# A change to a kernel

A Trainium2 kernel in raw Bass. Each change is traced through the code before it is run; then its result is given, and at the end why.

## The inputs

From the reference program:

~~~python
kernel_name = 'mk_xattn_ffn_d2_seqx_r8_640e4c'
~~~

The reference program's inputs, by name, type and shape:

~~~text
x: float32 [2, 256, 512]
ctx_4096: float32 [2, 512, 512]
mask_1x1xSxS2_ff0: float32 [1, 1, 256, 512]
L0_xattn_x1_scale: float32 [1]
L0_xattn_x1_zp: float32 [1]
L0_xattn_x2_scale: float32 [1]
L0_xattn_x2_zp: float32 [1]
L0_ffn_w_gate: float32 [1376, 512]
L0_ffn_w_up: float32 [1376, 512]
L0_ffn_w_down: float32 [512, 1376]
L1_xattn_q_proj_w: float32 [4096, 512]
L1_xattn_k_proj_w: float32 [1024, 512]
L1_xattn_v_proj_w: float32 [1024, 512]
L1_xattn_o_proj_w: float32 [512, 4096]
L1_xattn_q_norm_w: float32 [128]
L1_xattn_k_norm_w: float32 [128]
L1_ffn_router_w: float32 [512, 16]
L1_ffn_router_b: float32 [16]
L1_ffn_router_bias: float32 [16]
L1_ffn_ew1: float32 [16, 512, 128]
L1_ffn_eb1: float32 [16, 128]
L1_ffn_ew2: float32 [16, 512, 128]
L1_ffn_eb2: float32 [16, 128]
L1_ffn_ew3: float32 [16, 128, 512]
L1_ffn_eb3: float32 [16, 512]
L1_ffn_sw1: float32 [512, 256]
L1_ffn_sb1: float32 [256]
L1_ffn_sw2: float32 [512, 256]
L1_ffn_sb2: float32 [256]
L1_ffn_sw3: float32 [256, 512]
L1_ffn_sb3: float32 [512]
~~~

## The kernel

This version passes the check below. Parts that the changes do not touch are left out, as marked.

~~~python
import concourse.bass as bass
from concourse import mybir
from contextlib import ExitStack
F32 = mybir.dt.float32
F16 = mybir.dt.float16
BF16 = mybir.dt.bfloat16
ALU = mybir.AluOpType
ACT = mybir.ActivationFunctionType
AX = mybir.AxisListType
P = 128
B, SQ, D = 2, 256, 512
SKV = 512
TOK, KV = B * SQ, B * SKV
NT = TOK // P
KD = D // P
MT = KV // P
F = 1376
FT = (F + P - 1) // P
QB = 32
NCH = 3 * FT
H, HK, DH = 32, 8, 128
R = H // HK
NE, NS, INTER = 16, 2, 128
EX = NE + NS
EPS = 1e-5
# ... lines 26 to 28 left out
SX = 16.0
SW = 64.0
SXW = SX * SW
SINT = 2.0 ** -8
SP = 1024.0
RAW = 3
WS = FT
SC = 4
class Chain:
    def __init__(self, eng, sem):
        self.eng, self.sem, self.n, self.k = eng, sem, 0, 0
# ... lines 40 to 43 left out
    def link(self, ins):
        self.eng.wait_ge(self.sem, self.mark(ins))
    def wait(self, value):
        self.eng.wait_ge(self.sem, value)
    def loop(self, lo, hi, per, body):
        base, k = self.n, self.k
        with self.eng.Fori(lo, hi) as i:
            self.n = base + (i - lo) * per
            body(i)
            assert self.k - k == per, (self.k - k, per)
        self.n = base + (hi - lo) * per
# ... lines 55 to 60 stand in the diff
        eng.wait_ge(*there)
    eng.wait_ge(sem, value)
def block_kernel(nc, x, ctx, ctx_t, quant_par, ident_in, ffn_w, kv_w, mask, norm_w, wq, wo,
                 router_w, router_b, moe_w, moe_b, moe_b3, tri_in, out):
    es = ExitStack()
    with es:
        arena = es.enter_context(nc.sbuf_tensor("arena", [P, 202 * 256], F32))
# ... lines 68 to 92 left out
        wf = [carve(104, (WS, D), F16), carve(115, (WS, D), F16)]
        kw_raw = carve(126, (KD, D))
        kw = [carve(134, (2, KD * D), F16), carve(142, (2, KD * D), F16)]
# ... lines 96 to 100 left out
        sq0 = carve(182, (2, D))
        kn0 = carve(186, (1, D))
# ... lines 103 to 111 left out
        sqa = carve(160, (1, D))
        qn = carve(162, (1, D))
# ... lines 114 to 116 left out
        me_raw = carve(172, (2, 3 * D))
        me = [carve(184, (2, 3 * D), F16), carve(190, (2, 3 * D), F16)]
# ... lines 119 to 135 left out
        def small(name, shape, dtype=F32):
            return es.enter_context(nc.sbuf_tensor(name, [P] + list(shape), dtype))
# ... lines 138 to 140 left out
        ones = small("ones", [P], BF16)
        nh = small("nh", [16])
        par = small("par", [4])
        pc = small("pc", [8])
        st6 = small("st6", [NT, 6])
        mv = small("mv", [NT, 2])
        ve = small("ve", [NT])
        rs = small("rs", [NT])
        rq = small("rq", [NT])
        rsum = small("rsum", [NT])
        mm2 = small("mm2", [2, FT])
        ext = small("ext", [2])
        row2 = small("row2", [4])
# ... lines 154 to 161 stand in the diff
        den = small("den", [R])
        rden = small("rden", [R])
        mb = small("mb", [2, EX])
        mbs = small("mbs", [2, EX])
        def one(v, i):
            return v[:, bass.ds(i, 1)].squeeze(1) if not isinstance(i, int) else v[:, i]
        def cols(v, a, n):
            return v[:, bass.ds(a, n)]
        ps = es.enter_context(nc.psum_tensor("ps", [P, 8, 512], F32))
        def bank(i):
            return one(ps, i)
        def quarters(v):
            return v.rearrange("p (a b) -> p a b", a=4)
# ... lines 175 to 181 left out
        in_me, in_mp, stored = sem("in_me"), sem("in_mp"), sem("stored")
        own_v, own_a, own_g = sem("own_v"), sem("own_a"), sem("own_g")
        const_g, const_v = sem("const_g"), sem("const_v")
# ... lines 185 to 192 left out
        k_ps, k_sq, k_ms, k_rs, k_nm, k_t, k_hi, k_lo = (sem("k_ps"), sem("k_sq"), sem("k_ms"), sem("k_rs"),
                                                         sem("k_nm"), sem("k_t"), sem("k_hi"), sem("k_lo"))
# ... lines 195 to 204 left out
        a_q, a_sq, a_ms, a_rs, a_qn, a_qt, a_qh, a_ql = (sem("a_q"), sem("a_sq"), sem("a_ms"), sem("a_rs"),
# ... lines 206 to 210 left out
                                                           sem("gates_ready"), sem("g_t"), sem("g_c"))
        b3_ps, b3_x = sem("b3_ps"), sem("b3_x")
        m_sc, m_hi, m_lo, m_h, m_sg, m_u, m_v, m_hh, m_hl, m_y, m_x = (
# ... lines 214 to 219 stand in the diff
            for t, s in ((par, quant_par), (ident, ident_in), (nw, norm_w)):
                sp.dma_start(t[:, :], s).then_inc(in_par, 16)
            sp.dma_start(ctx_raw, ctx).then_inc(in_ctx, 16)
            sp.dma_start(ctx_t_raw, ctx_t).then_inc(in_ctt, 16)
            def sp_wait(s, value):
                wait_apart(sp, s, value, (in_x, 16))
            def ring(n):
                if not isinstance(n, int) or n >= 1:
                    sp_wait(in_raw, n * 16)
                if not isinstance(n, int) or n >= RAW:
                    sp_wait(w_deq, n - RAW + 1)
                sp.dma_start(one(raw, n % RAW), one(ffn_w, n)).then_inc(in_raw, 16)
            def kw_load(c):
                if c >= 1:
                    sp.wait_ge(kw_lo, c)
                sp.dma_start(kw_raw, kv_w[c]).then_inc(in_kw, 16)
# ... lines 236 to 243 left out
            sp.wait_ge(v_ps, 2 * MT)
            sp.dma_start(aq_raw[:, 0], wq[0]).then_inc(in_aq, 16)
            sp.dma_start(ao_raw[:, 0], wo[0]).then_inc(in_ao, 16)
            sp.wait_ge(d_ps, NT)
            sp.dma_start(mk, mask).then_inc(in_mask, 16)
            sp.dma_start(mb[:, :, :], moe_b).then_inc(in_mp, 16)
            def attention_weights(g):
                sp_wait(aw_lo, g * 8 - 4)
                sp.dma_start(aq_raw[:, 0], wq[bass.ds(g, 1)].squeeze(0)).then_inc(in_aq, 16)
                sp_wait(aw_lo, g * 8)
                sp.dma_start(ao_raw[:, 0], wo[bass.ds(g, 1)].squeeze(0)).then_inc(in_ao, 16)
            plain_loop(sp, 1, HK, attention_weights)
            for e in range(2):
                if e >= 1:
                    sp.wait_ge(in_me, 16 * e)
                sp.dma_start(me_raw[:, e], moe_w[e]).then_inc(in_me, 16)
            sp.wait_ge(a_x, H // R * NT)
            sp.dma_start(b3[0:NE + 1, 0], moe_b3).then_inc(in_mp, 16)
            sp.dma_start(rw_raw, router_w).then_inc(in_mp, 16)
            sp.dma_start(rbb, router_b).then_inc(in_mp, 16)
# ... lines 264 to 272 stand in the diff
            sp.wait_ge(stored, 16 * NT)
        @block.gpsimd
        def _(g):
            own = Chain(g, own_g)
            g.memset(nh[:, :], -0.5).then_inc(const_g, 1)
            g.memset(ones[:, :], 1.0).then_inc(const_g, 1)
            g.wait_ge(const_g, 1)
            def rstd(k):
                g.wait_ge(var_ready, k + 1)
                g.tensor_tensor(rs[:, :], ve[:, :], nh[:, 0:NT], ALU.pow).then_inc(rstd_ready, 1)
            rstd(0)
            def kw_split(c):
                g.wait_ge(in_kw, 16 * (c + 1))
                v = kw_raw.rearrange("p a b -> p (a b)")
                if c >= 2:
                    g.wait_ge(k_ps, (c - 1) * MT)
                g.tensor_scalar(v, v, SW, 1.0, ALU.mult, ALU.mult).then_inc(kw_sc, 1)
                g.wait_ge(kw_hi, c + 1)
                g.tensor_tensor(kw[1][:, c % 2], v, kw[0][:, c % 2], ALU.subtract).then_inc(kw_lo, 1)
            kw_split(0)
            rstd(1)
# ... lines 294 to 304 stand in the diff
                s = one(dsi, n % SC).unsqueeze(2).broadcast_to([P, D // QB, QB])
                g.tensor_tensor(v, v, s, ALU.mult).then_inc(w_div, 1)
            def scale_back(n):
                g.wait_ge(w_rnd, n + 1)
                v = one(raw, n % RAW).rearrange("p (a b) -> p a b", b=QB)
                s = one(dsc, n % SC).unsqueeze(2).broadcast_to([P, D // QB, QB])
                if not isinstance(n, int) or n >= 1:
# ... lines 312 to 326 stand in the diff
            kw_split(2)
            def v_low(u):
                g.wait_ge(v_cp, u + 1)
                c, m = u // MT, u % MT
                g.tensor_tensor(cols(one(vv[1], m), c * D, D), one(vf, u % 2), cols(one(vv[0], m), c * D, D),
                                ALU.subtract).then_inc(v_lo, 1)
            kw_split(3)
            weights(2 * FT, NCH, v_low)
            plain_loop(g, FT, 2 * MT, v_low)
            rstd(2)
            def attention_split(g_, part, k):
                src = (aq_raw, ao_raw)[part][:, 0, k * D:(k + 1) * D]
                lo, hi = (cols(one(w, g_ % 2), k * D, D) for w in ((aq, ao)[part][1], (aq, ao)[part][0]))
                if k == 0:
                    wait_apart(g, (in_aq, in_ao)[part], (g_ + 1) * 16, (const_g, 2))
                g.tensor_scalar(src, src, SW, 1.0, ALU.mult, ALU.mult).then_inc(aw_sc, 1)
                g.wait_ge(aw_hi, g_ * 8 + part * 4 + k + 1)
                g.tensor_tensor(lo, src, hi, ALU.subtract).then_inc(aw_lo, 1)
            for part in range(2):
                for k in range(4):
# ... lines 347 to 361 stand in the diff
            q_pow(0)
            attention_step(0, 0)
            with g.Fori(0, HK - 1) as j:
                for s in range(1, 5):
# ... lines 366 to 387 stand in the diff
                return a.activation(out_, in_, ACT.Copy, scale=scale, bias=bias)
            a.wait_ge(in_ctt, 16)
            for k in range(KD):
                copy(ct[0][:, k], ctx_t_raw[:, k], SX).then_inc(ct_hi, 1)
            def kw_high(c):
                a.wait_ge(kw_sc, c + 1)
                copy(kw[0][:, c % 2], kw_raw.rearrange("p a b -> p (a b)")).then_inc(kw_hi, 1)
            kw_high(0)
            for k in range(KD):
                a.wait_ge(q1t_ps, k + 1)
                copy(q1t[:, k], bank(k).bitcast(BF16)[:, 0:TOK]).then_inc(q1t_ready, 1)
            kw_high(1)
            def hidden_high(n, scale):
                for k in range(KD):
                    a.wait_ge(xt_ps, KD * n + k + 1)
                    copy(xt[0][:, k], bank(k), scale).then_inc(xt_hi, 1)
            hidden_high(0, 1.0)
            def k_square(u):
                a.wait_ge(k_ps, u + 1)
                if not isinstance(u, int) or u >= 2:
                    a.wait_ge(k_ms, u - 1)
                a.activation(one(sq0, u % 2), bank(4 + u % 2), ACT.Square).then_inc(k_sq, 1)
            def k_high(u):
                a.wait_ge(k_t, u + 1)
                c, m = u // MT, u % MT
# ... lines 413 to 423 stand in the diff
                if reused:
                    a.wait_ge(f_ps, n - WS + 1)
                copy(one(wf[0], n % WS), bank(2), SW).then_inc(w_hi, 1)
            def tile_out(n, dst, scale):
                a.wait_ge(f_ps, n + 1)
                copy(one(dst, n % FT), bank(n % 2), scale).then_inc(f_cp, 1)
# ... lines 430 to 434 left out
            plain_loop(a, 0, FT - 1, up_turn)
            tile_out(FT - 1, up, sx4)
            def quantise(src, j, i, done):
                copy(one(src, i), one(src, i), aqp[:, j, 0:1], MAGIC).then_inc(done, 1)
# ... lines 439 to 448 left out
            def v_out(u):
# ... lines 450 to 454 left out
                copy(one(vf, u % 2), bank(4 + u % 2), 1.0 / SW).then_inc(v_cp, 1)
# ... lines 456 to 465 left out
            def gate_sigmoid(i):
# ... lines 467 to 469 left out
                copy(one(sig, i % 2), one(sig, i % 2), 65536.0, MAGIC).then_inc(s_y, 1)
# ... lines 471 to 488 left out
            def out_high(i):
                a.wait_ge(o_int, i + 1)
                copy(one(og[0], i), one(gate, i)).then_inc(o_hi, 1)
# ... lines 492 to 506 left out
            def q_square(u):
                a.wait_ge(a_q, u + 1)
                a.activation(sqa[:, 0], bank(4), ACT.Square).then_inc(a_sq, 1)
            def q_high(u):
                a.wait_ge(a_qt, u + 1)
                copy(qt[0], quarters(bank(5)), nws[:, 0:1]).then_inc(a_qh, 1)
            def o_high(u):
                a.wait_ge(a_o, u + 1)
                copy(ot[0], quarters(bank(6)), 1.0 / SP).then_inc(a_oh, 1)
            def attention_step(j, s):
                u = 4 * j + s
                for h in range(R):
# ... lines 519 to 522 left out
                                 accum_out=den[:, h:h + 1]).then_inc(a_e, 1)
                more = not isinstance(j, int) or u + 1 < HK * NT
                if more:
# ... lines 526 to 534 stand in the diff
                    copy(pt[0][:, :, h * P:(h + 1) * P], quarters(bank(h))).then_inc(a_ph, 1)
                if not isinstance(j, int):
                    for i in range(2):
                        attention_high(j + 1, (s - 1) // 2, 2 * ((s - 1) % 2) + i)
            q_square(0)
            q_high(0)
            attention_step(0, 0)
            with a.Fori(0, HK - 1) as j:
                for s in range(1, 5):
                    attention_step(j, s)
# ... lines 545 to 559 stand in the diff
                e, q = 2 * j + s, s % 2
                a.wait_ge(m_h, 2 * e + 1)
                if not isinstance(j, int) or e >= 2:
                    a.wait_ge(m_u, e - 1)
                a.activation(sg[:, q], bank(2 * q), ACT.Sigmoid, bias=mb[:, 0, bass.ds(e, 1)], scale=1.0 / SXW).then_inc(m_sg, 1)
                a.wait_ge(m_v, e + 1)
                if not isinstance(j, int) or e >= 2:
# ... lines 567 to 573 stand in the diff
                for s in range(2):
                    expert_step(j, s)
            expert_step(EX // 2 - 1, 0)
            expert_step(EX // 2 - 1, 1)
        @block.tensor
        def _(pe):
            def product(out_, lhs, rhs, first, last):
                pe.matmul(out_, lhs[0], rhs[0], start=first, stop=False)
                pe.matmul(out_, lhs[0], rhs[1], start=False, stop=False)
                return pe.matmul(out_, lhs[1], rhs[0], start=False, stop=last)
# ... lines 584 to 590 left out
            pe.wait_ge(const_g, 2)
# ... lines 592 to 608 left out
            def hidden_transposes(n):
                pe.wait_ge(xn_ready, n + 1)
                for k in range(KD):
                    for t in range(NT):
                        mm = pe.transpose(bank(k)[:, t * P:(t + 1) * P], xn[:, t, k * P:(k + 1) * P], ident[:, :])
# ... lines 614 to 623 stand in the diff
                pe.wait_ge(kw_lo, u // MT + 1)
                if not isinstance(u, int) or u >= 2:
                    pe.wait_ge(k_nm, u - 1)
                kv_product(u, bank(4 + u % 2)).then_inc(k_ps, 1)
            def k_transposes(u):
                pe.wait_ge(k_nm, u + 1)
                if not isinstance(u, int) or u >= 1:
                    pe.wait_ge(k_lo, u)
                for h in range(4):
                    mm = pe.transpose(bank(6)[:, h * P:(h + 1) * P], kn0[:, 0, h * P:(h + 1) * P], ident[:, :])
                mm.then_inc(k_t, 1)
# ... lines 635 to 645 stand in the diff
                if not isinstance(n, int) or n >= 1:
                    pe.wait_ge(w_lo, n)
                for k in range(4):
                    mm = pe.transpose(bank(2)[:, k * P:(k + 1) * P], deq[:, 0, k * P:(k + 1) * P],
                                      ident[:, :])
                mm.then_inc(w_t, 1)
            def tile(n):
# ... lines 653 to 660 stand in the diff
            weight_transposes(0)
            def tile_turn(n):
                weight_transposes(n + 1)
# ... lines 664 to 666 left out
            plain_loop(pe, 2, FT - 1, tile_turn)
# ... lines 668 to 670 left out
            plain_loop(pe, FT, 2 * FT - 1, tile_turn)
            tile(2 * FT - 1)
            spread(2)
            def v_unit(u):
                pe.wait_ge(kw_lo, u // MT + 3)
# ... lines 676 to 689 left out
            def down(i, first=False, last=False):
                pe.wait_ge(o_lo, i + 1)
                for t in range(NT):
                    lhs = [cols(one(h, i), t * P, P) for h in og]
# ... lines 694 to 701 left out
            def q_unit(j, s):
                u, par_ = 4 * j + s, (j + s // 4) % 2
# ... lines 704 to 727 left out
            def values(j, s):
# ... lines 729 to 732 left out
                for k in range(KD):
                    lhs = [cols(w[:, b * KD + k], grp * DH, DH) for w in vv]
                    mm = product(bank(6), lhs, [w[:, k] for w in pt], k == 0, k == KD - 1)
                mm.then_inc(a_o, 1)
            def p_transposes(u):
                for h in range(R):
                    pe.wait_ge(a_p, 4 * u + h + 1)
                    for k in range(KD):
                        mm = pe.transpose(bank(h)[:, k * P:(k + 1) * P], pr[:, h, k * P:(k + 1) * P], ident[:, :])
                    mm.then_inc(a_pt, 1)
            def project(j, s):
                u, par_ = 4 * j + s, (j + s // 4) % 2
# ... lines 745 to 749 left out
                for h in range(R):
                    rhs = [cols(one(w, par_), h * D, D) for w in ao]
                    mm = product(bank(7), [w[:, h] for w in ot], rhs, h == 0, h == R - 1)
                mm.then_inc(a_y, 1)
            def attention_step(j, s):
                u = 4 * j + s
                more = not isinstance(j, int) or u + 1 < HK * NT
                scores(j, s)
                if more:
# ... lines 759 to 767 stand in the diff
            q_unit(0, 0)
            q_transposes(0)
            attention_step(0, 0)
            with pe.Fori(0, HK - 1) as j:
                for s in range(1, 5):
                    attention_step(j, s)
            for s in range(1, 4):
                attention_step(HK - 1, s)
            values(HK - 1, 3)
            project(HK - 1, 3)
# ... lines 778 to 780 left out
            for t in range(NT):
                for k in range(KD):
                    for i in range(2):
                        for w in range(2):
                            mm = pe.matmul(bank(4)[:, t * NE:(t + 1) * NE], xt[i][:, k, t * P:(t + 1) * P], rw[w][:, k],
# ... lines 786 to 792 stand in the diff
                    for k in range(KD):
                        lhs = [w[:, q, i * D + k * P:i * D + (k + 1) * P] for w in me]
                        mm = product(bank(2 * q + i), lhs, [h[:, k] for h in xt], k == 0, k == KD - 1)
# ... lines 796 to 801 stand in the diff
                    product(bank(4 + t), [h[:, q, t * P:(t + 1) * P] for h in ht],
                            [w[:, q, 2 * D:3 * D] for w in me], True, True).then_inc(m_y, 1)
            hidden(0, 0)
            hidden(1, 1)
            pe.wait_ge(gates_ready, 1)
            for t in range(NT):
                mm = pe.transpose(bank(5)[0:NE + 1, t * P:(t + 1) * P], gts[:, t, 1:EX], ident[:, :])
# ... lines 809 to 821 left out
        def _(v):
            own = Chain(v, own_v)
            def tt(out_, x_, y_, op):
                return v.tensor_tensor(out_, x_, y_, op)
            def ts(out_, x_, s1, o1, s2=None, o2=ALU.bypass):
                return v.tensor_scalar(out_, x_, s1, s2, o1, o2)
# ... lines 828 to 846 left out
            def norm_var():
                ts(ve[:, :], mv[:, :, 1], EPS, ALU.add).then_inc(var_ready, 1)
# ... lines 849 to 865 left out
            ts(flat(q1), flat(xn), MAGIC + 128.0, ALU.subtract).then_inc(q1_ready, 1)
            own.link(ts(flat(ctx_raw), flat(ctx_raw), MAGIC, ALU.add, MAGIC, ALU.max))
            ts(flat(q2), flat(ctx_raw), MAGIC + 255.0, ALU.min, MAGIC + 128.0, ALU.subtract).then_inc(q2_ready, 1)
# ... lines 869 to 875 left out
            for k in range(KD):
                v.wait_ge(ct_hi, k + 1)
                stt(ct[1][:, k], ctx_t_raw[:, k], SX, ct[0][:, k], ALU.mult, ALU.subtract).then_inc(ct_lo, 1)
# ... lines 879 to 900 left out
            def parameters(k, n, factor):
                v.tensor_reduce(ext[:, :], mm2[:, :, 0:n], AX.X, ALU.max).then_inc(ext_ready, 1)
# ... lines 903 to 906 left out
                yinv, lo, hi, s, s4, inv, z = (aqp[:, k, i:i + 1] for i in range(7))
# ... lines 908 to 916 left out
                ts(hi, lo, QMAX, ALU.add).then_inc(par_ready, 1)
# ... lines 918 to 921 left out
            own.link(ts(flat(xn), flat(xn), aqp[:, 0, 0:1], ALU.mult, MAGIC, ALU.add))
            own.link(clip(flat(xn), 0))
            ts(flat(xn), flat(xn), MAGIC, ALU.subtract, SINT, ALU.mult).then_inc(xn_ready, 1)
            def hidden_low(n, scale):
                for k in range(KD):
                    v.wait_ge(xt_hi, KD * n + k + 1)
                    stt(xt[1][:, k], bank(k), scale, xt[0][:, k], ALU.mult, ALU.subtract).then_inc(xt_lo, 1)
# ... lines 929 to 954 stand in the diff
                s, i = one(dsc, n % SC), one(dsi, n % SC)
                src = one(raw, n % RAW).rearrange("p (a b) -> p a b", b=QB)
                own.link(v.tensor_reduce(s, src, AX.X, ALU.max, apply_absolute_value=True))
                own.link(ts(s, s, 1.0 / 7.0, ALU.mult, TINY, ALU.max))
                v.reciprocal(i, s).then_inc(w_inv, 1)
            def round_weights(n):
                v.wait_ge(w_div, n + 1)
                w = one(raw, n % RAW)
                own.link(ts(w, w, 7.0, ALU.min, -8.0, ALU.max))
                ts(w, w, MAGIC, ALU.add, MAGIC, ALU.subtract).then_inc(w_rnd, 1)
# ... lines 965 to 986 stand in the diff
                    extrema(one(src, n % FT), n % FT)
                return after
            weights(0, FT, after=tile_extrema(up), per=2)
            own.wait(own.n)
            parameters(1, FT, 1.0)
            def dequantise(dst, k, i, ready, done):
                v.wait_ge(ready, i + 1)
                own.link(clip(one(dst, i), k))
                ts(one(dst, i), one(dst, i), MAGIC, ALU.subtract, aqp[:, k, 3:4], ALU.mult).then_inc(done, 1)
# ... lines 996 to 1010 left out
            def gate_turn(i):
# ... lines 1012 to 1015 left out
                stt(gt_, sg_, MAGIC, gt_, ALU.subtract, ALU.mult).then_inc(gs_done, 1)
# ... lines 1017 to 1023 left out
            stt(gt_, sg_, MAGIC, gt_, ALU.subtract, ALU.mult).then_inc(gs_done, 1)
# ... lines 1025 to 1036 left out
            def out_int(i):
                v.wait_ge(o_y, i + 1)
                own.link(clip(one(gate, i), 4))
                ts(one(gate, i), one(gate, i), MAGIC, ALU.subtract, SINT, ALU.mult).then_inc(o_int, 1)
            def out_low(i):
                v.wait_ge(o_hi, i + 1)
                tt(one(og[1], i), one(gate, i), one(og[0], i), ALU.subtract).then_inc(o_lo, 1)
# ... lines 1044 to 1047 left out
            own.loop(0, FT - 1, 1, out_turn)
            out_low(FT - 1)
            for t in range(NT):
                v.wait_ge(d_ps, t + 1)
                own.link(stt(xres[:, t], bank(t), aqp[:, 4, 4:5], xres[:, t], ALU.mult, ALU.add))
# ... lines 1053 to 1055 left out
            normalise(2)
            hidden_low(1, SX)
            v.wait_ge(in_mask, 16)
# ... lines 1059 to 1071 stand in the diff
                stt(qt[1], quarters(bank(5)), nws[:, 0:1], qt[0], ALU.mult, ALU.subtract).then_inc(a_ql, 1)
            def o_low(u):
                v.wait_ge(a_oh, u + 1)
                stt(ot[1], quarters(bank(6)), 1.0 / SP, ot[0], ALU.mult, ALU.subtract).then_inc(a_ol, 1)
            def add_out(j, s):
                t = s % 4
                v.wait_ge(a_y, 4 * j + s + 1)
                stt(xres[:, t], bank(7), 1.0 / SXW, xres[:, t], ALU.mult, ALU.add).then_inc(a_x, 1)
            def attention_step(j, s):
                u, t = 4 * j + s, s % 4
                more = not isinstance(j, int) or u + 1 < HK * NT
                for h in range(R):
                    if not isinstance(j, int) or u >= 1:
                        v.wait_ge(a_e, 4 * u - 3 + h)
# ... lines 1086 to 1105 stand in the diff
                if not isinstance(j, int) or u >= 1:
                    add_out(j, s - 1)
            q_mean(0)
            q_norm(0)
            q_low(0)
# ... lines 1111 to 1114 left out
            own.loop(0, HK - 1, 4, four_steps)
            for s in range(1, 4):
                attention_step(HK - 1, s)
            o_low(HK * NT - 1)
            add_out(HK - 1, 3)
            v.wait_ge(a_x, HK * NT)
# ... lines 1121 to 1132 left out
            tt(flat(rw[1]), flat(rw_raw), flat(rw[0]), ALU.subtract).then_inc(r_ws, 1)
# ... lines 1134 to 1141 left out
            tt(lg, lg, over(lmax, NE), ALU.subtract).then_inc(r_sub, 1)
# ... lines 1143 to 1171 left out
            ts(gsc, gts, 1.0 / SXW, ALU.mult).then_inc(gates_ready, 1)
            for t in range(NT):
                v.wait_ge(b3_ps, t + 1)
                stt(xres[:, t], bank(4 + t), 1.0, xres[:, t], ALU.mult, ALU.add).then_inc(b3_x, 1)
            def expert_step(j, s):
                e, q = 2 * j + s, s % 2
                v.wait_ge(m_sg, e + 1)
                stt(hu[:, q], bank(2 * q), mbs[:, 0, bass.ds(e, 1)], sg[:, q], ALU.add, ALU.mult).then_inc(m_u, 1)
                v.wait_ge(m_u, e + 1)
                v.wait_ge(m_h, 2 * e + 2)
                stt(hv[:, q], bank(2 * q + 1), mbs[:, 1, bass.ds(e, 1)], hu[:, q], ALU.add, ALU.mult).then_inc(m_v, 1)
                v.wait_ge(m_hh, e + 1)
                stt(ht[1][:, q], hv[:, q], 2.0 ** -16, ht[0][:, q], ALU.mult, ALU.subtract).then_inc(m_hl, 1)
            def expert_add(j, s):
                e = 2 * j + s
                for t in range(NT):
                    v.wait_ge(m_y, e * NT + t + 1)
# ... lines 1189 to 1252 left out
~~~

## The check

Each version is built for the chip and then run in the instruction-level simulator with its race detector on. The run must end, and the outputs must be finite and agree with the reference within bounds. A version can fail by a data race, a semaphore race, a deadlock, NaN or inf, wrong values, a read of memory that it has not written, or a refusal by the build. The simulator fills memory that was never written with NaN and refuses most reads of bytes that still belong to an earlier tile.

## Change 1, to the kernel above

~~~diff
--- before.py
+++ after.py
@@ -55,6 +55,8 @@
 def plain_loop(eng, lo, hi, body):
     with eng.Fori(lo, hi) as i:
         body(i)
+def held(eng, value):
+    return value if isinstance(value, int) else eng.snap(value)
 def wait_apart(eng, sem, value, there):
     if not isinstance(value, int):
         eng.compute_val(value)
@@ -154,8 +156,8 @@
         aqp = small("aqp", [5, 8])
         dsc = small("dsc", [SC, 16])
         dsi = small("dsi", [SC, 16])
-        ss = small("ss", [R])
-        rk = small("rk", [R])
+        ss = small("ss", [2, R])
+        rk = small("rk", [2, R])
         nw = small("nw", [2])
         nws = small("nws", [2])
         mneg = small("mneg", [R])
@@ -214,6 +216,12 @@
             sem("m_sc"), sem("m_hi"), sem("m_lo"), sem("m_h"), sem("m_sg"), sem("m_u"), sem("m_v"), sem("m_hh"),
             sem("m_hl"), sem("m_y"), sem("m_x"))
         block = es.enter_context(nc.Block())
+        def split_count(e, k):
+            if isinstance(e, int) and e == 0:
+                return k + 1
+            if k == 2:
+                return 3 * e + (5 if not (isinstance(e, int) and e == EX - 1) else 3)
+            return 3 * e + k + (1 if isinstance(e, int) and e == 1 else 0)
         @block.sync
         def _(sp):
             sp.dma_start(xres, x).then_inc(in_x, 16)
@@ -264,9 +272,10 @@
             sp.dma_start(tri, tri_in).then_inc(in_mp, 16)
             def expert_weights(e):
                 sp_wait(in_me, e * 16)
-                sp_wait(m_lo, (e - 1) * 3)
+                sp_wait(m_lo, split_count(e - 2, 2))
                 sp.dma_start(one(me_raw, e % 2), moe_w[bass.ds(e, 1)].squeeze(0)).then_inc(in_me, 16)
-            plain_loop(sp, 2, EX, expert_weights)
+            expert_weights(2)
+            plain_loop(sp, 3, EX, expert_weights)
             for t in range(NT):
                 sp.wait_ge(m_x, (EX - 1) * NT + t + 1)
                 sp.dma_start(out[:, t], xres[:, t]).then_inc(stored, 16)
@@ -294,11 +303,12 @@
             kw_split(1)
             def k_pow(u):
                 g.wait_ge(k_ms, u + 1)
-                if not isinstance(u, int) or u >= 1:
-                    g.wait_ge(k_nm, u)
-                g.tensor_tensor(rk[:, :], ss[:, :], nh[:, 0:R], ALU.pow).then_inc(k_rs, 1)
+                if not isinstance(u, int) or u >= 2:
+                    g.wait_ge(k_nm, u - 1)
+                g.tensor_tensor(one(rk, u % 2), one(ss, u % 2), nh[:, 0:R], ALU.pow).then_inc(k_rs, 1)
             k_pow(0)
-            plain_loop(g, 1, 2 * MT, k_pow)
+            k_pow(1)
+            plain_loop(g, 2, 2 * MT, k_pow)
             def divide(n):
                 g.wait_ge(w_inv, n + 1)
                 v = one(raw, n % RAW).rearrange("p (a b) -> p a b", b=QB)
@@ -312,15 +322,17 @@
                     g.wait_ge(w_t, n)
                 g.tensor_tensor(deq[:, 0].rearrange("p (a b) -> p a b", b=QB), v, s, ALU.mult).then_inc(w_deq, 1)
             def weights(lo, hi, extra=None):
-                divide(lo)
                 def turn(n):
                     divide(n + 1)
                     scale_back(n)
-                    if extra:
-                        extra(n - lo)
-                plain_loop(g, lo, hi - 1, turn)
+                    if extra and not (isinstance(n, int) and n == lo):
+                        extra(n - lo - 1)
+                divide(lo)
+                turn(lo)
+                plain_loop(g, lo + 1, hi - 1, turn)
                 scale_back(hi - 1)
                 if extra:
+                    extra(hi - 2 - lo)
                     extra(hi - 1 - lo)
             weights(0, FT)
             weights(FT, 2 * FT)
@@ -347,15 +359,15 @@
                     attention_split(0, part, k)
             def q_pow(u):
                 g.wait_ge(a_ms, u + 1)
-                g.tensor_tensor(rk[:, :], ss[:, :], nh[:, 0:R], ALU.pow).then_inc(a_rs, 1)
+                g.tensor_tensor(rk[:, 0], ss[:, 0], nh[:, 0:R], ALU.pow).then_inc(a_rs, 1)
             def attention_step(j, s):
                 u = 4 * j + s
-                if not isinstance(j, int) or u + 1 < HK * NT:
-                    q_pow(u + 1)
                 for h in range(R):
                     wait_apart(g, a_rd, 4 * u + h + 1, (const_g, 2))
                     g.tensor_scalar(pr[:, h], pr[:, h], rden[:, h:h + 1], SP, ALU.mult, ALU.mult)\
                      .then_inc(a_p, 1)
+                if not isinstance(j, int) or u + 1 < HK * NT:
+                    q_pow(u + 1)
                 if not isinstance(j, int):
                     for i in range(2):
                         attention_split(j + 1, (s - 1) // 2, 2 * ((s - 1) % 2) + i)
@@ -366,22 +378,32 @@
                     attention_step(j, s)
             for s in range(1, 4):
                 attention_step(HK - 1, s)
-            def expert_split(e, par_):
-                wait_apart(g, in_me, (e + 1) * 16, (const_g, 2))
+            def expert_split(e, q, k):
+                if k == 0:
+                    wait_apart(g, in_me, (e + 1) * 16, (const_g, 2))
                 if not isinstance(e, int) or e >= 2:
-                    wait_apart(g, m_y, (e - 1) * NT, (const_g, 2))
-                for k in range(3):
-                    src = me_raw[:, par_, k * D:(k + 1) * D]
-                    g.tensor_scalar(src, src, SW, 1.0, ALU.mult, ALU.mult).then_inc(m_sc, 1)
-                    g.wait_ge(m_hi, 3 * e + k + 1)
-                    g.tensor_tensor(me[1][:, par_, k * D:(k + 1) * D], src, me[0][:, par_, k * D:(k + 1) * D],
-                                    ALU.subtract).then_inc(m_lo, 1)
-            expert_split(0, 0)
+                    if k == 0:
+                        wait_apart(g, m_h, (e - 1) * 2, (const_g, 2))
+                    if k == 2:
+                        wait_apart(g, m_y, (e - 1) * NT, (const_g, 2))
+                src = me_raw[:, q, k * D:(k + 1) * D]
+                g.tensor_scalar(src, src, SW, 1.0, ALU.mult, ALU.mult).then_inc(m_sc, 1)
+                g.wait_ge(m_hi, split_count(e, k))
+                g.tensor_tensor(me[1][:, q, k * D:(k + 1) * D], src, me[0][:, q, k * D:(k + 1) * D],
+                                ALU.subtract).then_inc(m_lo, 1)
+            for k in range(3):
+                expert_split(0, 0, k)
             rstd(3)
-            expert_split(1, 1)
-            with g.Fori(1, EX // 2) as j:
+            expert_split(1, 1, 0)
+            expert_split(1, 1, 1)
+            def expert_turn(j):
                 for s in range(2):
-                    expert_split(2 * j + s, s)
+                    expert_split(2 * j + s, s, 0)
+                    expert_split(2 * j + s, s, 1)
+                    expert_split(2 * j + s - 1, 1 - s, 2)
+            expert_turn(1)
+            plain_loop(g, 2, EX // 2, expert_turn)
+            expert_split(EX - 1, 1, 2)
         @block.scalar
         def _(a):
             def copy(out_, in_, scale=1.0, bias=0.0):
@@ -413,11 +435,13 @@
                 copy(kt[0][:, bass.ds(4 * c, 4), bass.ds(m * P, P)], quarters(bank(6)), nws[:, 1:2]).then_inc(k_hi, 1)
             a.wait_ge(const_v, 3)
             k_square(0)
+            k_square(1)
             def k_turn(u):
-                k_square(u + 1)
+                k_square(u + 2)
                 k_high(u)
             k_turn(0)
-            plain_loop(a, 1, 2 * MT - 1, k_turn)
+            plain_loop(a, 1, 2 * MT - 2, k_turn)
+            k_high(2 * MT - 2)
             k_high(2 * MT - 1)
             def weight_high(n, reused=True):
                 a.wait_ge(w_t, n + 1)
@@ -526,9 +550,9 @@
                     q_square(u + 1)
                 if not isinstance(j, int) or u >= 1:
                     o_high(u - 1)
-                if more:
-                    q_high(u + 1)
                 for h in range(R):
+                    if more and h == R - 1:
+                        q_high(u + 1)
                     a.wait_ge(a_pt, 4 * u + h + 1)
                     if h == 0 and (not isinstance(j, int) or u >= 1):
                         a.wait_ge(a_o, u)
@@ -545,15 +569,16 @@
             for s in range(1, 4):
                 attention_step(HK - 1, s)
             o_high(HK * NT - 1)
-            def expert_high(e, par_):
-                for k in range(3):
-                    a.wait_ge(m_sc, 3 * e + k + 1)
-                    copy(me[0][:, par_, k * D:(k + 1) * D], me_raw[:, par_, k * D:(k + 1) * D]).then_inc(m_hi, 1)
-            expert_high(0, 0)
+            def expert_high(e, q, k):
+                a.wait_ge(m_sc, split_count(e, k))
+                copy(me[0][:, q, k * D:(k + 1) * D], me_raw[:, q, k * D:(k + 1) * D]).then_inc(m_hi, 1)
+            for k in range(3):
+                expert_high(0, 0, k)
             hidden_high(2, SX)
             a.wait_ge(r_sub, 1)
             a.activation(lg, lg, ACT.Exp).then_inc(r_exp, 1)
-            expert_high(1, 1)
+            expert_high(1, 1, 0)
+            expert_high(1, 1, 1)
             a.wait_ge(g_t, 1)
             copy(gt[0:NE + 1, 0], bank(5)[0:NE + 1, :]).then_inc(g_c, 1)
             def expert_step(j, s):
@@ -567,7 +592,10 @@
                     a.wait_ge(m_y, (e - 1) * NT)
                 copy(ht[0][:, q], hv[:, q], 2.0 ** -16).then_inc(m_hh, 1)
                 if not isinstance(j, int) or e + 2 < EX:
-                    expert_high(e + 2, q)
+                    expert_high(e + 2, q, 0)
+                    expert_high(e + 2, q, 1)
+                if not isinstance(j, int) or e + 1 < EX:
+                    expert_high(e + 1, 1 - q, 2)
             expert_step(0, 0)
             expert_step(0, 1)
             with a.Fori(1, EX // 2 - 1) as j:
@@ -614,10 +642,10 @@
                     mm.then_inc(xt_ps, 1)
             hidden_transposes(0)
             def kv_product(u, dst):
-                c, m = u // MT, u % MT
+                c, m = held(pe, u // MT % 2), held(pe, u % MT)
                 for k in range(KD):
                     lhs = [cols(one(h, k), m * P, P) for h in ct]
-                    rhs = [cols(one(h, c % 2), k * D, D) for h in kw]
+                    rhs = [cols(one(h, c), k * D, D) for h in kw]
                     mm = product(dst, lhs, rhs, k == 0, k == KD - 1)
                 return mm
             def k_unit(u):
@@ -635,11 +663,12 @@
             pe.wait_ge(ct_lo, KD)
             k_unit(0)
             k_unit(1)
-            k_transposes(0)
             def k_turn(u):
-                k_unit(u + 1)
+                k_unit(u + 2)
                 k_transposes(u)
-            plain_loop(pe, 1, 2 * MT - 1, k_turn)
+            k_turn(0)
+            plain_loop(pe, 1, 2 * MT - 2, k_turn)
+            k_transposes(2 * MT - 2)
             k_transposes(2 * MT - 1)
             def weight_transposes(n):
                 pe.wait_ge(w_deq, n + 1)
@@ -653,8 +682,9 @@
                 pe.wait_ge(w_lo, n + 1)
                 if not isinstance(n, int) or n >= 2:
                     pe.wait_ge(f_cp, n - 1)
+                slot = held(pe, n % WS)
                 for k in range(KD):
-                    lhs = [one(h, n % WS)[:, k * P:(k + 1) * P] for h in wf]
+                    lhs = [one(h, slot)[:, k * P:(k + 1) * P] for h in wf]
                     mm = product(bank(n % 2), lhs, [h[:, k] for h in xt], k == 0, k == KD - 1)
                 mm.then_inc(f_ps, 1)
             pe.wait_ge(xt_lo, KD)
@@ -759,9 +789,9 @@
                     q_unit(j, s + 1)
                 if not isinstance(j, int) or u >= 1:
                     values(j, s - 1)
+                p_transposes(u)
                 if more:
                     q_transposes(u + 1)
-                p_transposes(u)
                 if not isinstance(j, int) or u >= 1:
                     project(j, s - 1)
             pe.wait_ge(xt_lo, 2 * KD)
@@ -786,7 +816,7 @@
                                            start=k + i + w == 0, stop=k == KD - 1 and i + w == 2)
             mm.then_inc(r_ps, 1)
             def hidden(e, q):
-                pe.wait_ge(m_lo, 3 * e + 3)
+                pe.wait_ge(m_lo, split_count(e, 1))
                 if not isinstance(e, int) or e >= 2:
                     pe.wait_ge(m_v, e - 1)
                 for i in range(2):
@@ -796,6 +826,7 @@
                     mm.then_inc(m_h, 1)
             def experts_out(e, q):
                 pe.wait_ge(m_hl, e + 1)
+                pe.wait_ge(m_lo, split_count(e, 2))
                 for t in range(NT):
                     if not isinstance(e, int) or e >= 1:
                         pe.wait_ge(m_x, (e - 1) * NT + t + 1)
@@ -929,26 +960,31 @@
             hidden_low(0, 1.0)
             def k_mean(u):
                 v.wait_ge(k_sq, u + 1)
-                own.link(v.tensor_reduce(ss[:, :], quarters(one(sq0, u % 2)), AX.X, ALU.add))
-                ts(ss[:, :], ss[:, :], 1.0 / DH, ALU.mult, EPS * SXW * SXW, ALU.add).then_inc(k_ms, 1)
+                ms = one(ss, u % 2)
+                own.link(v.tensor_reduce(ms, quarters(one(sq0, u % 2)), AX.X, ALU.add))
+                ts(ms, ms, 1.0 / DH, ALU.mult, EPS * SXW * SXW, ALU.add).then_inc(k_ms, 1)
+            def k_norm(u):
                 v.wait_ge(k_rs, u + 1)
                 if not isinstance(u, int) or u >= 1:
                     v.wait_ge(k_t, u)
-                tt(quarters(kn0[:, 0]), quarters(bank(4 + u % 2)), rk[:, :].unsqueeze(2).broadcast_to([P, R, DH]),
+                tt(quarters(kn0[:, 0]), quarters(bank(4 + u % 2)), one(rk, u % 2).unsqueeze(2).broadcast_to([P, R, DH]),
                    ALU.mult).then_inc(k_nm, 1)
             def k_low(u):
                 c, m = u // MT, u % MT
                 v.wait_ge(k_hi, u + 1)
                 dst = [w[:, bass.ds(4 * c, 4), bass.ds(m * P, P)] for w in kt]
                 stt(dst[1], quarters(bank(6)), nws[:, 1:2], dst[0], ALU.mult, ALU.subtract).then_inc(k_lo, 1)
+            def k_turn(u):
+                k_mean(u + 2)
+                k_norm(u + 1)
+                k_low(u)
             k_mean(0)
             k_mean(1)
-            k_low(0)
-            def k_turn(u):
-                own.k += 0
-                k_mean(u + 1)
-                k_low(u)
-            own.loop(1, 2 * MT - 1, 1, k_turn)
+            k_norm(0)
+            k_turn(0)
+            own.loop(1, 2 * MT - 2, 1, k_turn)
+            k_norm(2 * MT - 1)
+            k_low(2 * MT - 2)
             k_low(2 * MT - 1)
             def block_scales(n):
                 v.wait_ge(in_raw, 16 * (n + 1))
@@ -965,22 +1001,29 @@
             def weight_low(n):
                 v.wait_ge(w_hi, n + 1)
                 stt(one(wf[1], n % WS), bank(2), SW, one(wf[0], n % WS), ALU.mult, ALU.subtract).then_inc(w_lo, 1)
-            def weights(lo, hi, skip=(), after=None, per=0):
+            def weights(lo, hi, after=None, per=0):
                 block_scales(lo)
                 block_scales(lo + 1)
                 round_weights(lo)
+                block_scales(lo + 2)
+                round_weights(lo + 1)
+                weight_low(lo)
                 def turn(n):
                     block_scales(n + 2)
+                    if after:
+                        after(n - 1)
                     round_weights(n + 1)
                     weight_low(n)
-                    if after:
-                        after(n)
-                own.loop(lo, hi - 2, 3 + per, turn)
+                own.loop(lo + 1, hi - 2, 3 + per, turn)
+                if after:
+                    after(hi - 3)
                 round_weights(hi - 1)
-                for n in (hi - 2, hi - 1):
-                    weight_low(n)
-                    if after:
-                        after(n)
+                weight_low(hi - 2)
+                if after:
+                    after(hi - 2)
+                weight_low(hi - 1)
+                if after:
+                    after(hi - 1)
             def tile_extrema(src):
                 def after(n):
                     v.wait_ge(f_cp, n + 1)
@@ -1059,13 +1102,13 @@
             own.link(ts(flat(mk), flat(mk), SXW, ALU.mult))
             def q_mean(u):
                 v.wait_ge(a_sq, u + 1)
-                own.link(v.tensor_reduce(ss[:, :], quarters(sqa[:, 0]), AX.X, ALU.add))
-                ts(ss[:, :], ss[:, :], 1.0 / DH, ALU.mult, EPS * SXW * SXW, ALU.add).then_inc(a_ms, 1)
+                own.link(v.tensor_reduce(ss[:, 0], quarters(sqa[:, 0]), AX.X, ALU.add))
+                ts(ss[:, 0], ss[:, 0], 1.0 / DH, ALU.mult, EPS * SXW * SXW, ALU.add).then_inc(a_ms, 1)
             def q_norm(u):
                 v.wait_ge(a_rs, u + 1)
                 if not isinstance(u, int) or u >= 1:
                     v.wait_ge(a_qt, u)
-                tt(quarters(qn[:, 0]), quarters(bank(4)), rk[:, :].unsqueeze(2).broadcast_to([P, R, DH]),
+                tt(quarters(qn[:, 0]), quarters(bank(4)), rk[:, 0].unsqueeze(2).broadcast_to([P, R, DH]),
                    ALU.mult).then_inc(a_qn, 1)
             def q_low(u):
                 v.wait_ge(a_qh, u + 1)
@@ -1086,20 +1129,20 @@
                     wait_apart(v, a_s, 4 * u + h + 1, (in_mask, 16))
                     v.tensor_tensor_reduce(sc[:, h], bank(h), mk[:, t % 2], -1.0 / SXW, 3.0e38, ALU.add, ALU.min,
                                            mneg[:, h:h + 1]).then_inc(a_sm, 1)
-                if more:
-                    q_mean(u + 1)
                 for h in range(R):
                     v.wait_ge(a_e, 4 * u + h + 1)
                     if h == 0 and (not isinstance(j, int) or u >= 1):
                         v.wait_ge(a_p, 4 * u)
                     v.reciprocal(rden[:, h:h + 1], den[:, h:h + 1]).then_inc(a_rd, 1)
                 if more:
-                    q_norm(u + 1)
+                    q_mean(u + 1)
                 if not isinstance(j, int) or u >= 1:
                     o_low(u - 1)
                 if more:
-                    q_low(u + 1)
+                    q_norm(u + 1)
                 for h in range(R):
+                    if more and h == R - 1:
+                        q_low(u + 1)
                     v.wait_ge(a_ph, 4 * u + h + 1)
                     tt(pt[1][:, :, h * P:(h + 1) * P], quarters(bank(h)), pt[0][:, :, h * P:(h + 1) * P],
                        ALU.subtract).then_inc(a_pl, 1)
~~~

### Trace

1. The hunks in order.
- `held` is new: it snaps a symbolic index.
- `ss` and `rk` become `[2, R]`.
- `split_count(e, k)` is new. SP expert loads wait on `m_lo` with it, and load 2 is peeled.
- GpSimd: `k_pow` alternates slots. `weights` peels a turn and lags `extra` by one. `q_pow` moves after the `a_p` products. `expert_split` is per piece, in a new order.
- ScalarE: `k_square` runs two ahead, `q_high` moves to h == 3, and `expert_high` is per piece.
- TensorE: snapped indices, `k_unit` two ahead, `q_transposes` after `p_transposes`, `hidden` waits for two pieces, `experts_out` for the third.
- VectorE: `k_mean`/`k_norm` are split. `weights` peels a turn and lags `after`. `q_mean`, `q_norm` and `q_low` move.

2. `held`. `u // MT % 2` is (u // MT) % 2, the old `c % 2`; m is u % 8. `slot` is n % 11. The selected addresses are unchanged, and the snap sits inside the body, so it is taken on each trip.

3. Space. Each of `ss`, `rk` grows 16 bytes. The arena is 202·1024 = 206848 bytes, and about 212,800 are usable (about 208 KiB), leaving about 6,000. The printed small tensors, in bytes:
- ones 256, nh 64, par 16, pc 32, st6 96, mv 32, ve/rs/rq/rsum 64
- mm2 88, ext 8, row2 16, aqp 160, dsc/dsi 512, ss/rk 64, nw/nws 16
- mneg/den/rden 48, mb/mbs 288

They sum to 1760, which leaves about 4,200 for lines 138 to 140, left out. Growth of 32 bytes gives no printed ground for an overflow.

4. K phase, liveness, MT = 8, u = 0..15. VectorE: mean 0, mean 1, norm 0, then turn(0) = mean 2, norm 1, low 0.
- mean 2 needs `k_sq` 3, so `k_ps` 3, so `k_unit(2)`, which waits `k_nm` 1. Norm 0 gives it.
- norm 1 needs `k_rs` 2 and `k_t` 1. `k_transposes(0)` follows `k_unit(2)` and needs `k_nm` 1. Met.
- low 0 needs `k_hi` 1. ScalarE issues it after square 2. Met.
- Middle, turn(7): mean 9 needs `k_unit(9)`, which waits `k_nm` 8, from norm 7 in turn(6). Norm 8 needs `k_t` 8 from transposes 7, which wait `k_lo` 7 from turn(6).
- End: the loops run 1..13. Norm 15 needs `k_t` 15; transposes 14 wait `k_nm` 15 and `k_lo` 14, both past. Low 14 and low 15 follow transposes 14 and 15.
All three engines cover 0..15 once.

5. K phase, reuse. Can mean u+2 overwrite `ss` slot u%2 while GpSimd reads it? Norm u precedes it on VectorE and waited `k_rs` u+1, so the read is complete. `k_pow(u)` writes `rk` slot u%2 after `k_nm` u-1, so norm u-2 has read it. `sq0` waits `k_ms` u-1. Bank 4+u%2 is rewritten after `k_nm` u-1, which also follows square u-2. Bank 6 waits `k_lo`. `kn0` waits `k_t`. The in-place `ms` is linked to the reduce. One link per trip matches `per` = 1.

6. GpSimd `weights`, FT = 11. For the third phase (22, 33): divide 22, divide 23, scale 22; loop n = 23..31 does extra(0..8); then scale 32, extra(9), extra(10). The next loop starts at 11, so each extra occurs once, and u starts at 0, never negative.
Could the lag starve `vf`? v_low(u-2) sits after scale_back(22+u-1), needing rounding 22+u-1 and `w_t` 22+u-1, i.e. transposes of chunk 22+u-2. None of these names chunk 22+u's high half. The third phase's ScalarE and TensorE turns are left out, so their exact position stays unseen; the printed lines show no cycle.

7. VectorE `weights(0, 11)`. Peeled: scales 0, 1, round 0, scales 2, round 1, low 0. Loop n = 1..8: scales n+2 (3..10), after n-1 (0..7), round n+1 (2..9), low n. Tail: after 8, round 10, low 9, after 9, low 10, after 10. Complete; links are 2 + 1 + `per`.
after(n-1) needs `f_cp` n: tile n-1 needs `w_lo` n from low n-1. Transposes n need round n, and divide n+1 before that scale_back needs scales n+1. All belong to turn n-1. after 8 needs scales 10 and round 9, given in turn 8.
`dsc` slot reuse: scales n+2 waits on ring(n+2), which waited `w_deq` n, i.e. scale_back n-1, past the old user n-2. Closed.
`skip` is gone from the signature; the other calls are left out and cannot be judged.

8. Attention, step u.
- VectorE reciprocals release `a_rd`; GpSimd scales all four `pr`, then q_pow(u+1). That waits `a_ms` from q_mean(u+1), which needs only `a_sq`.
- o_low(u-1) needs values(u-1), which precede p_transposes(u) on TensorE.
- q_norm(u+1) needs `a_rs`; met by q_pow.
- TensorE finishes p_transposes(u), then q_transposes(u+1) needs `a_qn`, issued before VectorE's `a_ph` loop.
- ScalarE copies h = 0..2, then q_high needs `a_qt`. No cycle, because VectorE's q_low at h == 3 waits `a_qh` only after norm is issued, and TensorE needs no h == 3 copy for q_transposes.

9. Attention, reuse. q_pow(u+1) overwrites `rk[:, 0]`, with no direct wait on q_norm(u). q_mean(u+1) comes after q_low(u), which waited `a_qh`, from `a_qt`, from `a_qn` of q_norm(u). So `a_ms` implies that read ended. `ss[:, 0]`: q_norm(u) waited `a_rs`. `qt` is overwritten after q_transposes, which follow scores(u) in program order, and the Trainium skill (TensorE page) says matmuls start and complete in program order. For u = 31 `more` is false and all moved pieces vanish together. The four links per loop trip remain.

10. Split numbering. GpSimd order: (0,0)1 (0,1)2 (0,2)3 (1,0)4 (1,1)5 (2,0)6 (2,1)7 (1,2)8 (3,0)9 (3,1)10 (2,2)11 ... (16,0)48 (16,1)49 (15,2)50 (17,0)51 (17,1)52 (16,2)53 (17,2)54.
Formula: (1,0) 3+0+1 = 4, (1,2) 8, (2,2) 11, (16,2) 53, (17,2) 51+3 = 54. All agree.
Does a symbolic e = 17, k = 2 occur, giving 56? GpSimd's loop reaches 2·8+1-1 = 16, ScalarE's 15+1 = 16, SP's 15. TensorE's loop is in lines 809 to 821, left out. The printed `hidden` must stop at 17, so a pairing with `experts_out` two behind would leave 16 and 17 outside; that is not proved here.

11. ScalarE order: (0,*), (1,0), (1,1); step 0: (2,0), (2,1), (1,2); step 1: (3,0), (3,1), (2,2); step 16: (17,1-0,2), count 54. It matches GpSimd, so `m_sc` and `m_hi` ordinals line up.

12. Expert reuse. Pieces 0, 1 of e overwrite `me` after `m_h` 2(e-1): hidden(e-2) finished both halves. Piece 2 waits `m_y` (e-1)·4: experts_out(e-2) finished. ScalarE's high write follows `m_sc`, so it inherits both. `me_raw`: load 2 waits `m_lo` 3, load 3 waits 8, load 17 waits 50; each is piece 2 of e-2, the slot's last read. Each load also waits `in_me` for its predecessor, so no increments mix.

13. Expert liveness. (3,0) needs load 3, which needs (1,2), number 8, earlier. (2,2) needs `m_y` 4: experts_out(0) needs `m_hl` 1 and `m_lo` 3. experts_out(1) needs number 8, which needs `m_h` 2 and ScalarE step 0. ScalarE step e waits for (e+1, 2), needing `m_y` 4e, i.e. experts_out(e-1), whose inputs came from step e-1. hidden(2) needs `m_lo` 7 and `m_v` 1. Last: experts_out(17) needs 54, reached after step 16. No cycle.

14. Weighing. No printed line yields a fault. The riskiest new access is the early overwrite of `me` pieces 0 and 1 while the third is in use; `wait_apart(g, m_h, (e - 1) * 2, ...)` and the separate `m_y` wait for k == 2 close it. The remaining doubt lies in the unseen TensorE expert loop and the other `weights` calls. The forecast is a pass.

Verdict before the run: it passes the check (chance of passing: 87 in 100).

### Result

The version passed the check.

## Why change 1 passed

A near version failed with a data race:

~~~text
RaceCondition: Single-core race (core 0)
READ(arena) without proper synchronization with prior op WRITE(arena) that updates in_me to 64, but this READ only waited on in_me >= 48. The prior op is SDMA packets on HWDGE queue of SP (qSPDynamicHW) engines 0,1,2,3,4,5,6,7,8,9,10,11,12,13,14,15 (#68 on engine 0).
Prior Instruction I-194 :  SP DMACopy out=[dt.float32@arena_set:R[SP_tmp_188][[51712, 128], [1, 1536]], R64[SP_bcreg0_lo:SP_bcreg0_hi]] in=[dt.float32@in_moe_w_set:R[SP_tmp_192][[1536, 128], [1, 1536]], R64[SP_bcreg0_lo:SP_bcreg0_hi]] queue=qSPDynamicHW mode=Copy oob_is_err=True cce_op=AluOpType.bypass single_packet=False ant_dge_precooked=True  update:S[in_me]+=16
[cut]
~~~

From that version to this one (the hunks that bear on the fault; 12 others are left out):

~~~diff
--- before.py
+++ after.py
@@ -273,7 +273,8 @@
             def expert_weights(e):
                 sp_wait(in_me, e * 16)
-                sp_wait(m_lo, (e - 1) * 3)
+                sp_wait(m_lo, split_count(e - 2, 2))
                 sp.dma_start(one(me_raw, e % 2), moe_w[bass.ds(e, 1)].squeeze(0)).then_inc(in_me, 16)
-            plain_loop(sp, 2, EX, expert_weights)
+            expert_weights(2)
+            plain_loop(sp, 3, EX, expert_weights)
             for t in range(NT):
                 sp.wait_ge(m_x, (EX - 1) * NT + t + 1)
@@ -562,13 +570,14 @@
                 attention_step(HK - 1, s)
             o_high(HK * NT - 1)
-            def expert_high(e, par_):
-                for k in range(3):
-                    a.wait_ge(m_sc, 3 * e + k + 1)
-                    copy(me[0][:, par_, k * D:(k + 1) * D], me_raw[:, par_, k * D:(k + 1) * D]).then_inc(m_hi, 1)
-            expert_high(0, 0)
+            def expert_high(e, q, k):
+                a.wait_ge(m_sc, split_count(e, k))
+                copy(me[0][:, q, k * D:(k + 1) * D], me_raw[:, q, k * D:(k + 1) * D]).then_inc(m_hi, 1)
+            for k in range(3):
+                expert_high(0, 0, k)
             hidden_high(2, SX)
             a.wait_ge(r_sub, 1)
             a.activation(lg, lg, ACT.Exp).then_inc(r_exp, 1)
-            expert_high(1, 1)
+            expert_high(1, 1, 0)
+            expert_high(1, 1, 1)
             a.wait_ge(g_t, 1)
             copy(gt[0:NE + 1, 0], bank(5)[0:NE + 1, :]).then_inc(g_c, 1)
@@ -814,4 +827,5 @@
             def experts_out(e, q):
                 pe.wait_ge(m_hl, e + 1)
+                pe.wait_ge(m_lo, split_count(e, 2))
                 for t in range(NT):
                     if not isinstance(e, int) or e >= 1:
~~~

The version holds because every count on the expert path follows GpSimd's new order, in which `expert_split(1, 1, 2)` comes after pieces 0 and 1 of expert 2. It is the 8th `m_lo` increment. Load 3 overwrites slot 1 of `me_raw`. `sp_wait(m_lo, split_count(e - 2, 2))` makes it wait for 8, by which time GpSimd has finished its last read of that slot, and ScalarE's copy, awaited through `m_hi`, has finished too.

The near version already had the split order but kept `sp_wait(m_lo, (e - 1) * 3)`. For e = 3 that is 6, which is piece (2, 0). SP could then issue load 3, the DMA that raises `in_me` to 64, while piece (1, 2) was still to be read.

The reader had behind it only the wait for expert 2, `in_me` 48, which matches the message. The message does not name the reader. It is likely GpSimd's read of piece (1, 2). ScalarE's old `expert_high(1, 1)`, whose third wait was `m_sc` 6, reached by (2, 0), is an unlikely reader: if GpSimd waited for `m_hi` 6 in (2, 0), as in the version that passed, that copy had ended before `m_lo` reached 6. It would have copied the piece before its scaling, a separate fault that the message does not report.

The deciding rule, from the code and the message: a buffer that an engine reads may be reloaded only once the last read is known complete, as here by a wait for its count. The near version's `experts_out` also had no wait of its own for the third piece.

On a chip. No chip run of this version is shown, and a pass in the simulator leaves that open.

The trace in hindsight. The forecast was right. Step 12 decided it: "load 3 waits 8, load 17 waits 50", resting on the order listed in step 10. Those counts recompute as 3 + 5 = 8 and 45 + 5 = 50. Step 14 ranked the early overwrite of `me` as riskiest, while the near version broke at the reload of `me_raw`, which step 12 had already closed. Steps 3, 6, 7 and 10 left doubts on left-out lines: the remaining small tensors, the third-phase turns, the other `weights` calls and TensorE's expert loop. The pass settles these for the build and the simulator only.

To carry over. When a split into pieces reorders the increments of a shared counter, recompute every wait on that counter, including the DMA queue's wait before it reloads the source slot, as the ordinal of that slot's last read.
